# A change to a kernel

A Trainium2 kernel in raw Bass. Each change is traced through the code before it is run; then its result is given, and at the end why.

## The inputs

The reference program's inputs, by name, type and shape:

~~~text
x: float32 [2500, 256]
src: int32 [40000]
dst: int32 [40000]
edge_type_8: int32 [40000]
L0_gnn_W1: float32 [8, 256, 256]
L0_gnn_self_w1: float32 [256, 256]
L0_gnn_b1: float32 [256]
L0_gnn_W2: float32 [8, 256, 256]
L0_gnn_self_w2: float32 [256, 256]
L0_gnn_b2: float32 [256]
L0_ffn_gate_w: float32 [256, 8]
L0_ffn_gate_b: float32 [8]
L0_ffn_w1: float32 [8, 256, 1024]
L0_ffn_b1: float32 [8, 1024]
L0_ffn_w2: float32 [8, 1024, 256]
L0_ffn_b2: float32 [8, 256]
~~~

## The kernel

This version passes the check below. Parts that the changes do not touch are left out, as marked.

~~~python
from contextlib import ExitStack
import numpy as np
import concourse.bass as bass
from concourse import mybir
F32 = mybir.dt.float32
I32 = mybir.dt.int32
U32 = mybir.dt.uint32
ALU = mybir.AluOpType
ACT = mybir.ActivationFunctionType
AX = mybir.AxisListType
N, D, R, E = 2500, 256, 8, 40000
P = 125
NK = N // P
H = D // 128
TERMS = R + 1
CHUNKS = E // P
GROUP_CHUNKS = 16
GROUPS = CHUNKS // GROUP_CHUNKS
WIN = 16
KEYS = R * WIN
GROUP_WIN = 152
WINDOW_PASSES = -(-N // WIN)
NPAD = ((WINDOW_PASSES - 1) * WIN + GROUP_WIN + 127) // 128 * 128
EDGE_TILE, EDGE_TILES = 80, 4
RING = 16
HOTS = 8
OFFSETS = 8
SUMS = 4
STAGE = 8
STAGES = GROUP_CHUNKS // STAGE
SPAN = GROUP_WIN * R * H
SUMMED_CREDIT = RING + 1
ADDED_CREDIT = SUMMED_CREDIT + 1
W_STEPS = R * H * H
SELF_BLOCKS = 5
SELF_COLS = N // SELF_BLOCKS
EPS = 1e-5
EXPERTS, FF = 8, 1024
FT = FF // 128
CAP = -(-5 * N // (4 * EXPERTS))
SLOT_TILE, SLOT_TILES = 98, 4
SLOTS = SLOT_TILE * SLOT_TILES
assert RING == GROUP_CHUNKS and CAP <= SLOTS and GROUPS % 2 == 0 and RING % STAGE == 0 and GROUP_CHUNKS % RING == 0
B2_AT = EXPERTS * FT
GNN_AT = B2_AT + EXPERTS * H
BIASES = GNN_AT + 2 * H
NO_ROW = 8192
FLT_MAX = 3.4028234663852886e38
NAN_INF_TO = 10000.0
def w_steps_after(u):
    first, slots = 1, GROUP_CHUNKS - 3
    done = lambda v: min(W_STEPS, max(0, (v - first) * W_STEPS // slots))
    return range(done(u), done(u + 1))
def build(nc, io, out):
    with ExitStack() as ctx:
        def sb(name, shape, dt=F32):
            return ctx.enter_context(nc.sbuf_tensor(name, shape, dt))
        def sem(name):
            return ctx.enter_context(nc.semaphore(name))
        table = [nc.dram_tensor(f"table{l}", (N, D), F32, kind="Internal").ap() for l in range(2)]
        disp = nc.dram_tensor("dispatched", (EXPERTS * SLOTS, 2 * D), F32, kind="Internal").ap()
        slot_map = nc.dram_tensor("slot_map", (EXPERTS * SLOTS, 2), U32, kind="Internal").ap()
        rows = sb("rows", [P, NK, 2, D])
        f_rows, x_rows = rows[:, :, 0, :], rows[:, :, 1, :]
        cols = [sb(f"cols{i}", [128, H, NPAD]) for i in range(2)]
        accum = sb("accum", [128, 2 * SPAN])
        weights = [sb(f"weights{l}", [128, H, TERMS, D]) for l in range(2)]
        ring = sb("ring", [P, RING, D])
        hot = sb("hot", [P, HOTS, KEYS])
        ring_flat = ring[:, :, :].rearrange("p q d -> p (q d)")
        edges_i = ring_flat[:EDGE_TILE, 0:1500].bitcast(I32).rearrange("q (j t e) -> q j t e", j=3, t=EDGE_TILES)
        edges_f = ring_flat[:EDGE_TILE, 1500:3000].rearrange("q (j t e) -> q j t e", j=3, t=EDGE_TILES)
        edges_t = sb("edges_t", [P, 3, CHUNKS + GROUP_CHUNKS])
        spans = sb("spans", [EDGE_TILE, 2, EDGE_TILES])
        low, spread, place_in_group = (ring_flat[0:1, 3000 + i * CHUNKS:3000 + (i + 1) * CHUNKS] for i in range(3))
        first_start = sb("first_start", [1, CHUNKS])[:, :]
        flag = sb("flag", [1, 16])
        start_row = sb("start_row", [1, CHUNKS])
        off_f = sb("off_f", [1, CHUNKS])
        off_i = sb("off_i", [1, CHUNKS], I32)
        base_i = sb("base_i", [1, GROUPS], I32)
        passes_i = sb("passes_i", [1, 1], I32)
        key = sb("key", [P, CHUNKS + HOTS])
# ... lines 84 to 118 left out
        def slot_tiles(flat, at):
            return flat[:SLOT_TILE, at:at + SLOT_TILES * D].rearrange("p (j d) -> p j d", j=SLOT_TILES)
# ... lines 121 to 127 left out
        bank = [ctx.enter_context(nc.psum_tensor(f"bank{i}", [128, 512], F32)) for i in range(8)]
        chunk_sum = [bank[4 + i][:, 0:H * KEYS].rearrange("p (h k) -> p h k", h=H) for i in range(SUMS)]
        edges_in, gate_in, bias_in = sem("edges_in"), sem("gate_in"), sem("bias_in")
        x_in = [sem(f"x_in{i}") for i in range(4)]
        weights_in = [sem("weights_in0"), sem("weights_in1")]
        consts = sem("consts")
        dve_consts = sem("dve_consts")
# ... lines 135 to 146 left out
        L = []
        for l in range(2):
            s = lambda name: sem(f"{name}_{l}")
            L.append(dict(
                table_in=s("table_in"), rows_out=s("rows_out"), starts=s("starts"), starts_wide=s("starts_wide"),
                keyed=s("keyed"), staged=s("staged"), slot=[s(f"slot{q}") for q in range(RING)],
                hot=s("hot"), summed=s("summed"), added=s("added"), zeroed=s("zeroed"), w_done=s("w_done"),
                w_added=s("w_added"), self_done=s("self_done"), self_out=s("self_out"), cols_in=s("cols_in"),
                complete=s("complete"), relu=s("relu"), back=s("back"), back_a=s("back_a"), back_v=s("back_v"),
                claimed=s("claimed")))
        logits_done, scores_ready, exps_ready = sem("logits_done"), sem("scores_ready"), sem("exps_ready")
        totals_ready, before_ready = sem("totals_ready"), sem("before_ready")
        slots_ready, info_ready = sem("slots_ready"), sem("info_ready")
        pair = lambda name: [sem(f"{name}0"), sem(f"{name}1")]
        ew1_in, ew2_in, slot_rows_in, slot_res_in, info_in = map(
            pair, ("ew1_in", "ew2_in", "slot_rows_in", "slot_res_in", "info_in"))
        slots_turned, slot_cols_v, slot_cols_a = sem("slots_turned"), sem("slot_cols_v"), sem("slot_cols_a")
        mid_done, mid_a, mid_v = sem("mid_done"), sem("mid_a"), sem("mid_v")
        y_done, y_cols_in = sem("y_done"), sem("y_cols_in")
        y_turned, y_scaled, y_range, y_result, y_sent = (
            sem("y_turned"), sem("y_scaled"), sem("y_range"), sem("y_result"), pair("y_sent"))
        def passes_of(eng):
            eng.wait_ge(passes_ready, 1)
            return eng.value_load(passes_i[0:1, 0:1], min_val=1, max_val=WINDOW_PASSES)
        def strided_cols(buf, h, k0, nk):
            return buf[:, h, 0:N].rearrange("c (p k) -> c k p", k=NK)[:, k0:k0 + nk, :]
        block = ctx.enter_context(nc.Block())
        @block.sync
        def _(sp):
            x_v = io["x"].rearrange("(p k) d -> p k d", k=NK)
            for i in range(4):
                sp.dma_start(x_rows[:, 5 * i:5 * i + 5, :], x_v[:, 5 * i:5 * i + 5, :]).then_inc(x_in[i], 16)
            sp.dma_start(bias_rows[0:B2_AT, :], io["L0_ffn_b1"].rearrange("e (t c) -> (e t) c", c=128))\
              .then_inc(bias_in, 16)
            sp.dma_start(bias_rows[B2_AT:GNN_AT, :], io["L0_ffn_b2"].rearrange("e (h c) -> (e h) c", c=128))\
              .then_inc(bias_in, 16)
            for l in range(2):
                at = GNN_AT + H * l
                sp.dma_start(bias_rows[at:at + H, :], io[f"L0_gnn_b{l + 1}"].rearrange("(h c) -> h c", c=128))\
                  .then_inc(bias_in, 16)
            def load_weights(l):
                for h in range(H):
                    sp.dma_start(weights[l][:, h, 0:R, :],
                                 io[f"L0_gnn_W{l + 1}"][:, h * 128:h * 128 + 128, :].rearrange("r c o -> c r o"))\
                      .then_inc(weights_in[l], 16)
                    sp.dma_start(weights[l][:, h, R, :], io[f"L0_gnn_self_w{l + 1}"][h * 128:h * 128 + 128, :])\
                      .then_inc(weights_in[l], 16)
            t_v = table[0].rearrange("(p k) d -> p k d", k=NK)
            for i in range(5):
# ... lines 196 to 216 left out
            def load_w1(e, v):
                sp.dma_start(ew1[v], io["L0_ffn_w1"][bass.ds(e, 1), :, :].rearrange("a (h c) f -> c (a h) f", c=128))\
                  .then_inc(ew1_in[v], 16)
            def load_w2(e, v):
                sp.dma_start(ew2[v], io["L0_ffn_w2"][bass.ds(e, 1), :, :].rearrange("a (t c) d -> c (a t) d", c=128))\
                  .then_inc(ew2_in[v], 16)
            def slot_part(e, part):
                return disp[bass.ds(e * SLOTS, SLOTS), part * D:(part + 1) * D].rearrange(
                    "(p j) d -> p j d", j=SLOT_TILES)
            def load_info(e, v):
                sp.dma_start(slot_info[v][:, :, :], slot_map[bass.ds(e * SLOTS, SLOTS), :].rearrange(
                    "(p j) w -> p j w", j=SLOT_TILES)).then_inc(info_in[v], 16)
# ... lines 229 to 256 left out
        def _(pool):
# ... lines 258 to 275 left out
            def normalise(nth):
                pool.wait_ge(norm_ready, nth)
                for k in range(3, NK, 4):
                    pool.tensor_scalar(f_rows[:, k, :], x_rows[:, k, :], ln[:, 0, k:k + 1], ln[:, 4, k:k + 1],
                                       ALU.subtract, ALU.mult).then_inc(rows_ready_p, 1)
            normalise(1)
            for l in range(2):
                S = L[l]
                passes = passes_of(pool)
                with pool.Fori(0, passes) as k:
                    with pool.Fori(0, GROUPS) as g:
                        for u in range(GROUP_CHUNKS):
                            q = u % RING
                            if u % STAGE == 0:
                                pool.wait_ge(S["staged"], k * (GROUPS * STAGES) + g * STAGES + (u // STAGE + 1))
                                pool.wait_ge(S["summed"],
                                             k * CHUNKS + g * GROUP_CHUNKS + (u + STAGE + SUMMED_CREDIT - RING))
                                pool.sem_inc(S["claimed"], 1)
                                pool.wait_ge(S["table_in"], 5 * 16)
                            pool.indirect_dma_start(
                                ring[:, q, :], None, table[l],
                                bass.IndirectOffsetOnAxis(ap=stage[:, u // STAGE, u % STAGE:u % STAGE + 1], axis=0),
                            ).then_inc(S["slot"][q], 16)
            normalise(2)
            def to_slots(dest, source, done):
                for k in range(NK):
                    pool.indirect_dma_start(
                        dest, bass.IndirectOffsetOnAxis(ap=slot_to[:, k:k + 1], axis=0), source(k), None,
                        bounds_check=EXPERTS * SLOTS - 1, oob_is_err=False).then_inc(done, 16)
            pool.wait_ge(disp_zero, (2 * EXPERTS + 1) * 16)
            pool.wait_ge(slots_ready, 1)
# ... lines 307 to 309 left out
            for k in range(NK):
                pool.indirect_dma_start(
                    out, bass.IndirectOffsetOnAxis(ap=token_over[:, k:k + 1], axis=0), x_rows[:, k, :], None,
                    bounds_check=N - 1, oob_is_err=False).then_inc(over_out, 16)
            def send(half, v):
                e = half * 2 + v
# ... lines 316 to 323 left out
                for j in range(SLOT_TILES):
                    pool.indirect_dma_start(
                        out, bass.IndirectOffsetOnAxis(ap=slot_info[v][:, j, 0:1], axis=0), y_out[v][:, j, :], None,
                        bounds_check=N - 1, oob_is_err=False).then_inc(y_sent[v], 16)
            with pool.Fori(0, EXPERTS // 2) as half:
                for v in range(2):
# ... lines 330 to 334 left out
        def _(act):
            for j, name in enumerate(("dst", "edge_type_8", "src")):
                act.dma_start(edges_i[:, j, :, :],
                              io[name].rearrange("(t q e) -> q t e", q=EDGE_TILE, e=P)).then_inc(edges_in, 16)
            act.wait_ge(edges_in, 3 * 16)
            for j in range(3):
                nc.scalar.activation(edges_f[:, j], edges_i[:, j], ACT.Copy).then_inc(edges_as_f, 1)
            act.wait_ge(edges_turned, 3)
            nc.scalar.activation(edges_t[:, 0, 0:CHUNKS], bank[4][:P, 0:CHUNKS], ACT.Copy).then_inc(edges_copied, 1)
            nc.scalar.activation(edges_t[:, 1, 0:CHUNKS], bank[5][:P, 0:CHUNKS], ACT.Copy, scale=float(WIN), bias=1.0)\
                .then_inc(edges_copied, 1)
            nc.scalar.activation(edges_t[:, 2, CHUNKS:], bank[6][:P, 0:GROUP_CHUNKS], ACT.Copy)
            nc.scalar.activation(edges_t[:, 2, 0:CHUNKS], bank[6][:P, 0:CHUNKS], ACT.Copy).then_inc(edges_copied, 1)
            act.drain()
            def stage_indices(l, c, s):
                nc.scalar.activation(stage[:, s, :], edges_t[:, 2, bass.ds(c, STAGE)], ACT.Copy)\
                    .then_inc(L[l]["staged"], 1)
            def clear_accum(l, odd):
                nc.scalar.activation(
                    accum[:, bass.ds(odd * SPAN, SPAN)].rearrange("c (a b) -> c a b", b=GROUP_WIN),
                    zeros[:, None, 0:GROUP_WIN].to_broadcast([128, R * H, GROUP_WIN]), ACT.Copy)\
                    .then_inc(L[l]["zeroed"], 1)
            for s in range(STAGES):
                stage_indices(0, s * STAGE, s)
            act.wait_ge(consts, 1)
            clear_accum(0, 0)
            act.wait_ge(bias_turned, 1)
            nc.scalar.activation(bias_cols[:, :], bank[3][:, 0:BIASES], ACT.Copy)\
                .then_inc(bias_copied, 1)
            act.wait_ge(var_ready, 1)
            nc.scalar.activation(ln[:, 3, :], ln[:, 2, :], ACT.Sqrt).then_inc(std_ready, 1)
            def turned_out(first, count, per, dest):
                for i in range(count):
                    act.wait_ge(turned, first + i + 1)
                    nc.scalar.activation(dest(i), bank[4 + (first + i) % 4][:, 0:4 * per]
                                         .rearrange("c (k p) -> c k p", k=4), ACT.Copy).then_inc(turned_used, 1)
            def dest_cols(buf):
                return lambda i: strided_cols(buf, i % H, 4 * (i // H), 4)
            turned_out(0, 5 * H, P, dest_cols(cols[0]))
            for l in range(2):
                S = L[l]
                act.wait_ge(bias_copied, 1)
                at = GNN_AT + H * l
                for i in range(SELF_BLOCKS * H):
                    b, h = i // H, i % H
                    act.wait_ge(S["self_done"], i + 1)
                    nc.scalar.activation(cols[1 - l][:, h, b * SELF_COLS:(b + 1) * SELF_COLS],
                                         bank[4 + i % 4][:, 0:SELF_COLS], ACT.Identity,
                                         bias=bias_cols[:, at + h:at + h + 1]).then_inc(S["self_out"], 1)
                passes = passes_of(act)
                with act.Fori(0, passes) as k:
                    with act.Fori(0, GROUPS) as g:
                        for s in range(STAGES):
                            act.wait_ge(S["slot"][(s + 1) * STAGE - 1], k * (GROUPS * 16) + g * 16 + 16)
                            stage_indices(l, g * GROUP_CHUNKS + (GROUP_CHUNKS + s * STAGE), s)
                        act.wait_ge(S["w_done"], k * (GROUPS * H) + g * H + 2 * H)
                        clear_accum(l, (g + 1) % 2)
                if l == 0:
                    for i in range(0, NK // 2, 2):
                        act.wait_ge(S["back"], i + 1)
                        nc.scalar.activation(f_rows[:, 2 * i:2 * i + 2, :],
                                             bank[4 + i % 4][:P, :].rearrange("p (k d) -> p k d", k=2), ACT.Relu)\
                            .then_inc(S["back_a"], 1)
                    for s in range(STAGES):
                        stage_indices(1, s * STAGE, s)
                    clear_accum(1, 0)
                    act.wait_ge(S["back"], NK // 2)
                    nc.scalar.activation(cols[1][:, 1, 0:N], cols[1][:, 1, 0:N], ACT.Relu).then_inc(S["relu"], 1)
            act.drain().then_inc(clears_done, 1)
            act.wait_ge(var_ready, 2)
            nc.scalar.activation(ln[:, 3, :], ln[:, 2, :], ACT.Sqrt).then_inc(std_ready, 1)
            turned_out(5 * H, 5 * H, P, dest_cols(cols[1]))
            act.wait_ge(scores_ready, 1)
            nc.scalar.activation(lg[:, 1], lg[:, 0], ACT.Exp).then_inc(exps_ready, 1)
            def expert(half, v, first):
                e = half * 2 + v
                act.wait_ge(slots_turned, e * H + 2)
                nc.scalar.activation(slot_cols[v][:, 1, :], bank[5][:, 0:SLOTS], ACT.Copy).then_inc(slot_cols_a, 1)
                for t in range(0, FT, 2):
                    act.wait_ge(mid_done, e * FT + (t + 1))
                    nc.scalar.activation(hmid[v][:, t, :], bank[0][:, 0:SLOTS], ACT.Relu,
                                         bias=bias_cols[:, bass.ds(e * FT + t, 1)]).then_inc(mid_a, 1)
                if not first:
                    scale(half - (1 - v), 1 - v)
                for h in range(H):
                    act.wait_ge(y_done, e * H + (h + 1))
                    nc.scalar.activation(y_cols[v][:, h, :], bank[6 + h][:, 0:SLOTS], ACT.Identity,
                                         bias=bias_cols[:, bass.ds(B2_AT + e * H + h, 1)]).then_inc(y_cols_in, 1)
            def scale(half, v):
                e = half * 2 + v
                act.wait_ge(info_in[v], half * 16 + 16)
                for j in range(SLOT_TILES):
                    act.wait_ge(y_turned, e * 2 + (j // 2 + 1))
                    nc.scalar.activation(y_raw[v][:, j, :], bank[2 + j // 2][:SLOT_TILE, j % 2 * D:(j % 2 + 1) * D],
                                         ACT.Copy, scale=slot_info[v][:, j, 1:2].bitcast(F32)).then_inc(y_scaled, 1)
            expert(0, 0, True)
            expert(0, 1, False)
            with act.Fori(1, EXPERTS // 2) as half:
# ... lines 433 to 436 left out
        def _(pe):
            pe.wait_ge(consts, 1)
            for j in range(3):
                pe.wait_ge(edges_as_f, j + 1)
                for t in range(EDGE_TILES):
                    last = nc.tensor.transpose(bank[4 + j][:P, t * EDGE_TILE:(t + 1) * EDGE_TILE], edges_f[:, j, t, :],
                                               ident[0:EDGE_TILE, 0:EDGE_TILE])
                last.then_inc(edges_turned, 1)
            pe.wait_ge(spans_done, 1)
            for m in range(2):
                for t in range(EDGE_TILES):
                    last = nc.tensor.matmul(bank[m][0:1, t * EDGE_TILE:(t + 1) * EDGE_TILE], spans[:, m, t:t + 1],
                                            ident[0:EDGE_TILE, 0:EDGE_TILE], start=True, stop=True)
            last.then_inc(spans_turned, 1)
            pe.wait_ge(bias_in, 4 * 16)
            nc.tensor.transpose(bank[3][:, 0:BIASES], bias_rows[:, :], ident[0:BIASES, 0:BIASES])\
                .then_inc(bias_turned, 1)
            def turn_rows(first, rows, ready):
                for i in range(5 * H):
                    k0, h, n = 4 * (i // H), i % H, first + i
                    pe.wait_ge(rows_ready, ready * (NK // 4 * 3) + k0 // 4 * 3 + 3)
                    pe.wait_ge(rows_ready_p, ready * (NK // 4) + k0 // 4 + 1)
                    if i >= 4:
                        pe.wait_ge(turned_used, n - 3)
                    for j in range(4):
                        last = nc.tensor.transpose(bank[4 + n % 4][:, j * P:(j + 1) * P],
                                                   rows[:, k0 + j, h * 128:(h + 1) * 128], ident[0:P, 0:P])
                    last.then_inc(turned, 1)
            pe.wait_ge(edges_copied, 3)
            turn_rows(0, f_rows, 0)
            for l in range(2):
                S = L[l]
                pe.sem_inc(S["summed"], SUMMED_CREDIT)
                pe.sem_inc(S["w_done"], 2 * H)
                feats = cols[l]
                if l == 0:
                    pe.wait_ge(turned_used, 5 * H)
                else:
                    pe.wait_ge(L[0]["relu"], 2)
                    pe.wait_ge(L[0]["back_a"], 5)
                    pe.wait_ge(L[0]["back_v"], 5)
                pe.wait_ge(weights_in[l], 2 * H * 16)
                for i in range(SELF_BLOCKS * H):
                    b, ho = i // H, i % H
                    if i >= 4:
                        pe.wait_ge(S["self_out"], i - 3)
                    for h in range(H):
                        last = nc.tensor.matmul(bank[4 + i % 4][:, 0:SELF_COLS],
                                                weights[l][:, h, R, ho * 128:(ho + 1) * 128],
                                                feats[:, h, b * SELF_COLS:(b + 1) * SELF_COLS],
                                                start=(h == 0), stop=(h == H - 1))
                    last.then_inc(S["self_done"], 1)
                pe.wait_ge(S["self_out"], SELF_BLOCKS * H)
                def weight_step(k, g, w):
                    ho, r, h = w // (R * H), w % (R * H) // H, w % H
                    if w == 0:
                        pe.wait_ge(S["added"], k * CHUNKS + g * GROUP_CHUNKS + ADDED_CREDIT)
                    if r == h == 0:
                        pe.wait_ge(S["w_added"], k * (GROUPS * H) + (g - 1) * H + (ho + 1))
                    at = ((g - 1) % 2) * SPAN + (h * R + r) * GROUP_WIN
                    ins = nc.tensor.matmul(bank[2 + ho][:, 0:GROUP_WIN], weights[l][:, h, r, ho * 128:(ho + 1) * 128],
                                           accum[:, bass.ds(at, GROUP_WIN)],
                                           start=(r == h == 0), stop=(w % (R * H) == R * H - 1))
                    if w % (R * H) == R * H - 1:
                        ins.then_inc(S["w_done"], 1)
                def group(k, g, first=False):
                    chunks = pe.snap(k * CHUNKS + g * GROUP_CHUNKS)
                    hots = pe.snap(k * (CHUNKS + HOTS) + g * GROUP_CHUNKS)
                    gathers = pe.snap(k * (GROUPS * 16) + g * 16)
                    for u in range(GROUP_CHUNKS):
                        q = u % RING
                        pe.wait_ge(S["slot"][q], gathers + 16)
                        pe.wait_ge(S["hot"], hots + (u + 1))
                        pe.wait_ge(S["added"], chunks + (u + ADDED_CREDIT - SUMS + 1))
                        for h in range(H):
                            last = nc.tensor.matmul(chunk_sum[u % SUMS][:, h, :], ring[:, q, h * 128:(h + 1) * 128],
                                                    hot[:, u % HOTS, :], start=True, stop=True)
                        last.then_inc(S["summed"], 1)
                        if not first:
                            for w in w_steps_after(u):
                                weight_step(k, g, w)
                passes = passes_of(pe)
                with pe.Fori(0, passes) as k:
                    pe.wait_ge(S["starts"], k + 1)
                    nc.tensor.matmul(bank[0][:P, 0:CHUNKS], ones[0:1, 0:P], start_row[0:1, :], start=True, stop=True)\
                        .then_inc(S["starts_wide"], 1)
                    group(k, 0, first=True)
                    with pe.Fori(1, GROUPS) as g:
                        group(k, g)
                    for w in range(W_STEPS):
                        weight_step(k, GROUPS, w)
                res = cols[1 - l]
                pe.wait_ge(S["complete"], 1)
                for i in range(NK // 2):
                    if i >= 4:
                        if l == 0 and i % 2 == 0:
                            pe.wait_ge(S["back_a"], (i - 4) // 2 + 1)
                        elif l == 0:
                            pe.wait_ge(S["back_v"], (i - 4) // 2 + 1)
                        else:
                            pe.wait_ge(S["back_v"], i - 3)
                    for j in range(4):
                        k0, h = 2 * i + j // H, j % H
                        last = nc.tensor.transpose(bank[4 + i % 4][:P, j * 128:(j + 1) * 128],
                                                   strided_cols(res, h, k0, 1)[:, 0, :], ident[:, :])
                    last.then_inc(S["back"], 1)
            pe.wait_ge(L[1]["back_v"], NK // 2)
            turn_rows(5 * H, f_rows, 1)
            pe.wait_ge(turned_used, 2 * 5 * H)
            pe.wait_ge(gate_in, 2 * 16)
            for k in range(NK):
                for h in range(H):
                    last = nc.tensor.matmul(bank[2][:P, k * EXPERTS:(k + 1) * EXPERTS],
                                            strided_cols(cols[1], h, k, 1)[:, 0, :], gate_w[:, h, :],
                                            start=(h == 0), stop=(h == H - 1))
            last.then_inc(logits_done, 1)
            pe.wait_ge(totals_ready, 1)
            nc.tensor.matmul(bank[3][:P, 0:EXPERTS], tri[:, :], counts[:, :, NK - 1], start=True, stop=True)\
                .then_inc(before_ready, 1)
            def turn_slots(half, v):
                e = half * 2 + v
                pe.wait_ge(slot_rows_in[v], half * 16 + 16)
                for h in range(H):
                    pe.wait_ge(slot_cols_a if h else slot_cols_v, e + 1)
                    for j in range(SLOT_TILES):
                        last = nc.tensor.transpose(bank[4 + h][:, j * SLOT_TILE:(j + 1) * SLOT_TILE],
                                                   slot_rows[v][:, j, h * 128:(h + 1) * 128],
                                                   ident[0:SLOT_TILE, 0:SLOT_TILE])
                    last.then_inc(slots_turned, 1)
            def turn_back(half, v):
                e = half * 2 + v
                pe.wait_ge(y_cols_in, e * H + H)
                if not (isinstance(e, int) and e == 0):
                    pe.wait_ge(y_scaled, e * SLOT_TILES)
                for j in range(SLOT_TILES):
                    for h in range(H):
                        at = j % 2 * D + h * 128
                        last = nc.tensor.transpose(bank[2 + j // 2][:SLOT_TILE, at:at + 128],
                                                   y_cols[v][:, h, j * SLOT_TILE:(j + 1) * SLOT_TILE], ident[:, :])
                    if j % 2:
                        last.then_inc(y_turned, 1)
            def expert(half, v, first=False, last_one=False):
                e = half * 2 + v
                pe.wait_ge(slot_cols_v, e + 2)
                pe.wait_ge(slot_cols_a, e + 2)
                pe.wait_ge(ew1_in[v], half * 16 + 16)
                for t in range(FT):
                    pe.wait_ge(mid_v if t % 2 else mid_a, e * (FT // 2) + (t // 2 + 1))
                    for h in range(H):
                        last = nc.tensor.matmul(bank[t % 2][:, 0:SLOTS], ew1[v][:, h, t * 128:(t + 1) * 128],
                                                slot_cols[v][:, h, :], start=(h == 0), stop=(h == H - 1))
                    last.then_inc(mid_done, 1)
                if not first:
                    turn_back(half - (1 - v), 1 - v)
# ... lines 591 to 595 left out
                for ho in range(H):
                    if not first:
                        pe.wait_ge(y_cols_in, e * H)
                    for t in range(FT):
                        last = nc.tensor.matmul(bank[6 + ho][:, 0:SLOTS], ew2[v][:, t, ho * 128:(ho + 1) * 128],
                                                hmid[v][:, t, :], start=(t == 0), stop=(t == FT - 1))
                    last.then_inc(y_done, 1)
            turn_slots(0, 0)
            expert(0, 0, first=True)
# ... lines 605 to 612 left out
        def _(dve):
            V = nc.vector
# ... lines 615 to 621 left out
            def layer_norm(nth, arrived):
# ... lines 623 to 646 left out
                for k in range(NK):
                    if k % 4 != 3:
                        V.tensor_scalar(f_rows[:, k, :], x_rows[:, k, :], ln[:, 0, k:k + 1], ln[:, 4, k:k + 1],
                                        ALU.subtract, ALU.mult).then_inc(rows_ready, 1)
            layer_norm(1, lambda k: dve.wait_ge(x_in[k // 5], 16))
            dve.wait_ge(spans_turned, 1)
            V.tensor_copy(low, bank[0][0:1, 0:CHUNKS])
            def by_group(v):
                return v.rearrange("a (g c) -> a g c", c=GROUP_CHUNKS)
            def of_first(v):
                return by_group(v)[:, :, 0:1].to_broadcast([1, GROUPS, GROUP_CHUNKS])
# ... lines 658 to 679 left out
            for l in range(2):
                S = L[l]
# ... lines 682 to 685 left out
                def windows(k):
                    dve.drain()
                    V.tensor_scalar(start_row[:, :], first_start, moved, None, ALU.add).then_inc(S["starts"], 1)
                    dve.drain()
                    V.tensor_tensor(moved, moved, step, ALU.add)
                    V.tensor_tensor(by_group(off_f[:, :]), by_group(start_row[:, :]), of_first(start_row[:, :]),
                                    ALU.subtract)
                    V.tensor_copy(base_i[:, :], by_group(start_row[:, :])[:, :, 0])
                    dve.drain()
                    V.tensor_copy(off_i[:, :], off_f[:, :])
                    dve.wait_ge(edges_copied, 3)
                    dve.wait_ge(S["starts_wide"], k + 1)
                    V.tensor_tensor(key_t[:, 0, :], edges_t[:, 0, 0:CHUNKS], bank[0][:P, 0:CHUNKS], ALU.subtract)
                    dve.drain()
                    V.tensor_tensor(key_t[:, 1, :], key_t[:, 0, :], edges_t[:, 1, 0:CHUNKS], ALU.add)
                    V.tensor_scalar(key_t[:, 2, :], key_t[:, 0, :], 0.0, None, ALU.is_ge)
                    dve.drain()
                    V.scalar_tensor_tensor(key_t[:, 2, :], key_t[:, 0, :], float(WIN), key_t[:, 2, :],
                                           ALU.is_lt, ALU.mult)
                    dve.drain()
                    V.tensor_tensor(key_t[:, 1, :], key_t[:, 1, :], key_t[:, 2, :], ALU.mult)
                    dve.drain()
                    V.tensor_scalar(key[:, 0:CHUNKS], key_t[:, 1, :], -1.0, None, ALU.add)
                    dve.drain()
                def one_hot(c, u):
                    V.tensor_scalar(hot[:, u % HOTS, :], key_iota[:, :], key[:, bass.ds(c, 1)],
                                    None, ALU.is_equal).then_inc(S["hot"], 1)
                def add_chunk(chunks, buf, off, u):
                    at = accum[:, bass.ds(buf, SPAN)].rearrange("c (h r n) -> c h r n", h=H, r=R)\
                        [:, :, :, bass.ds(off, WIN)]
                    dve.wait_ge(S["summed"], chunks + (u + SUMMED_CREDIT + 1))
                    dve.wait_ge(S["added"], chunks + (u + ADDED_CREDIT))
                    V.tensor_tensor(at, chunk_sum[u % SUMS].rearrange("c h (r n) -> c h r n", r=R), at, ALU.add)\
                        .then_inc(S["added"], 1)
                def add_weighted(k, g, ho):
                    base = dve.value_load(base_i[0:1, bass.ds(g - 1, 1)], min_val=0, max_val=NPAD - GROUP_WIN)
                    at = res[:, ho, bass.ds(base, GROUP_WIN)]
                    dve.wait_ge(S["w_done"], k * (GROUPS * H) + g * H + (ho + 3))
                    dve.wait_ge(S["w_added"], k * (GROUPS * H) + g * H + ho)
                    V.tensor_tensor(at, bank[2 + ho][:, 0:GROUP_WIN], at, ALU.add).then_inc(S["w_added"], 1)
                def group(k, g, first=False):
                    chunks = dve.snap(k * CHUNKS + g * GROUP_CHUNKS)
                    column = dve.snap(g * GROUP_CHUNKS)
                    buf = dve.snap((g % 2) * SPAN)
                    for u in range(GROUP_CHUNKS):
                        if u % OFFSETS == 0:
                            dve.load(off_regs, off_i[0:1, bass.ds(column + u, OFFSETS)])
                            offs = [dve.snap(r, min_val=0, max_val=GROUP_WIN - WIN) for r in off_regs]
                        if u == 0:
                            dve.wait_ge(S["zeroed"], k * GROUPS + g + 1)
                        add_chunk(chunks, buf, offs[u % OFFSETS], u)
                        one_hot(column + (u + HOTS), u)
                        if not first and u in (GROUP_CHUNKS // 2 + 1, GROUP_CHUNKS - 1):
                            add_weighted(k, g, int(u == GROUP_CHUNKS - 1))
                passes = passes_of(dve)
                dve.wait_ge(S["self_out"], SELF_BLOCKS * H)
                with dve.Fori(0, passes) as k:
                    windows(k)
                    for u in range(HOTS):
                        one_hot(u, u)
                    group(k, 0, first=True)
                    with dve.Fori(1, GROUPS) as g:
                        group(k, g)
                    for ho in range(H):
                        add_weighted(k, GROUPS, ho)
                dve.drain().then_inc(S["complete"], 1)
                if l == 0:
                    for i in range(1, NK // 2, 2):
                        dve.wait_ge(S["back"], i + 1)
                        V.tensor_scalar(f_rows[:, 2 * i:2 * i + 2, :],
                                        bank[4 + i % 4][:P, :].rearrange("p (k d) -> p k d", k=2), 0.0, None, ALU.max)\
                            .then_inc(S["back_v"], 1)
                    dve.wait_ge(S["back"], NK // 2)
                    V.tensor_scalar(res[:, 0, 0:N], res[:, 0, 0:N], 0.0, None, ALU.max).then_inc(S["relu"], 1)
                else:
                    for i in range(NK // 2):
                        dve.wait_ge(S["back"], i + 1)
                        V.tensor_tensor(x_rows[:, 2 * i:2 * i + 2, :], x_rows[:, 2 * i:2 * i + 2, :],
                                        bank[4 + i % 4][:P, :].rearrange("p (k d) -> p k d", k=2), ALU.add)\
                            .then_inc(S["back_v"], 1)
            layer_norm(2, lambda k: dve.wait_ge(L[1]["back_v"], k // 2 + 1))
            wide = [P, NK, EXPERTS]
            dve.wait_ge(logits_done, 1)
            dve.wait_ge(gate_in, 2 * 16)
            V.tensor_tensor(lg[:, 0], bank[2][:P, 0:NK * EXPERTS].rearrange("p (k e) -> p k e", k=NK),
                            gate_b[:, None, :].to_broadcast(wide), ALU.add)
            dve.drain()
            V.tensor_reduce(tok[:, 0, :], lg[:, 0], AX.X, ALU.max)
            dve.drain()
            V.tensor_tensor(lg[:, 0], lg[:, 0], tok[:, 0, :, None].to_broadcast(wide), ALU.subtract)\
                .then_inc(scores_ready, 1)
            dve.wait_ge(exps_ready, 1)
# ... lines 778 to 780 left out
            dve.drain()
            V.tensor_tensor(lg[:, 2], lg[:, 1], tok[:, 2, :, None].to_broadcast(wide), ALU.mult)
            dve.drain()
            best = tok[:, 3, :]
            V.tensor_reduce(best, lg[:, 2], AX.X, ALU.max)
            dve.drain()
            V.tensor_tensor(lg[:, 3], lg[:, 2], tok[:, 3, :, None].to_broadcast(wide), ALU.is_equal)
            dve.drain()
            V.scalar_tensor_tensor(lg[:, 0], e_iota[:, None, :].to_broadcast(wide), float(-EXPERTS), lg[:, 3],
                                   ALU.add, ALU.mult)
            dve.drain()
# ... lines 792 to 800 left out
            for e in range(EXPERTS):
                last = V.tensor_tensor_scan(counts[:, e, :], picked[:, e, :], zeros[:P, 0:NK], 0.0, ALU.add, ALU.add)
            last.then_inc(totals_ready, 1)
            dve.wait_ge(before_ready, 1)
            place = lg[:, 1].rearrange("p k e -> p (k e)").rearrange("p (e k) -> p e k", e=EXPERTS)
# ... lines 806 to 832 left out
            def result(half, v):
# ... lines 834 to 844 left out
                V.tensor_tensor(y_out[v], y_out[v], slot_res[v], ALU.add).then_inc(y_result, 1)
            def expert(half, v, first):
                e = half * 2 + v
                dve.wait_ge(slots_turned, e * H + 1)
                V.tensor_copy(slot_cols[v][:, 0, :], bank[4][:, 0:SLOTS]).then_inc(slot_cols_v, 1)
                for t in range(1, FT, 2):
                    dve.wait_ge(mid_done, e * FT + (t + 1))
                    V.tensor_scalar(hmid[v][:, t, :], bank[1][:, 0:SLOTS],
                                    bias_cols[:, bass.ds(e * FT + t, 1)], 0.0, ALU.add, ALU.max).then_inc(mid_v, 1)
                if not first:
                    result(half - (1 - v), 1 - v)
# ... lines 856 to 863 left out
INPUTS = ["x", "src", "dst", "edge_type_8", "L0_gnn_W1", "L0_gnn_self_w1", "L0_gnn_b1", "L0_gnn_W2",
          "L0_gnn_self_w2", "L0_gnn_b2", "L0_ffn_gate_w", "L0_ffn_gate_b", "L0_ffn_w1", "L0_ffn_b1",
          "L0_ffn_w2", "L0_ffn_b2"]
SHAPES = {"x": (N, D), "src": (E,), "dst": (E,), "edge_type_8": (E,),
# ... lines 868 to 871 left out
def declare(nc):
    io = {n: nc.dram_tensor(f"in_{n}", SHAPES[n], I32 if n in ("src", "dst", "edge_type_8") else F32,
                            kind="ExternalInput").ap() for n in INPUTS}
    build(nc, io, nc.dram_tensor("out", (N, D), F32, kind="ExternalOutput").ap())
def kernel(**inputs):
    import concourse.bacc as bacc
    from concourse.bass_utils import run_bass_kernel_spmd
    nc = bacc.Bacc("TRN2", target_bir_lowering=False, num_devices=1)
    declare(nc)
    arrays = {f"in_{n}": np.ascontiguousarray(inputs[n]) for n in INPUTS}
    return run_bass_kernel_spmd(nc, [arrays], core_ids=[0]).results[0]["out"]
~~~

## The check

Each version is built for the chip and then run in the instruction-level simulator with its race detector on. The run must end, and the outputs must be finite and agree with the reference within bounds. A version can fail by a data race, a semaphore race, a deadlock, NaN or inf, wrong values, a read of memory that it has not written, or a refusal by the build. The simulator fills memory that was never written with NaN and refuses most reads of bytes that still belong to an earlier tile. The race detector takes semaphore waits and drains, with what follows from them, as order. Queue order serves between TensorE's matmuls and transposes, except in the row-tile case below; on another engine it does not order a compute instruction's write after an earlier compute instruction's read, whatever the distance. It also counts as data races, when nothing orders them, two engines on one PSUM bank and 32-partition quadrant, reads included; two matmuls from different row tiles of one tiling mode into one bank and quadrant; and two Pool instructions in which different Q7 cores both read or both write the same 16 partitions, the cores being counted from each operand's start partition. A wait on an engine's compute instruction covers its earlier compute instructions. Most reads of SBUF or PSUM bytes last written under another tensor's name are refused, padding included.

## Change 1, to the kernel above

~~~diff
--- before.py
+++ after.py
@@ -34,12 +34,14 @@
 W_STEPS = R * H * H
 SELF_BLOCKS = 5
 SELF_COLS = N // SELF_BLOCKS
+SELF_AT = 4
 EPS = 1e-5
 EXPERTS, FF = 8, 1024
 FT = FF // 128
 CAP = -(-5 * N // (4 * EXPERTS))
 SLOT_TILE, SLOT_TILES = 98, 4
 SLOTS = SLOT_TILE * SLOT_TILES
+assert SELF_AT + SELF_BLOCKS * H <= GROUP_CHUNKS
 assert RING == GROUP_CHUNKS and CAP <= SLOTS and GROUPS % 2 == 0 and RING % STAGE == 0 and GROUP_CHUNKS % RING == 0
 B2_AT = EXPERTS * FT
 GNN_AT = B2_AT + EXPERTS * H
@@ -165,6 +167,8 @@
         y_done, y_cols_in = sem("y_done"), sem("y_cols_in")
         y_turned, y_scaled, y_range, y_result, y_sent = (
             sem("y_turned"), sem("y_scaled"), sem("y_range"), sem("y_result"), pair("y_sent"))
+        def in_register(eng, value):
+            return value if isinstance(value, int) else eng.snap(value)
         def passes_of(eng):
             eng.wait_ge(passes_ready, 1)
             return eng.value_load(passes_i[0:1, 0:1], min_val=1, max_val=WINDOW_PASSES)
@@ -373,22 +377,27 @@
             turned_out(0, 5 * H, P, dest_cols(cols[0]))
             for l in range(2):
                 S = L[l]
+                def ahead(k, g):
+                    for s in range(STAGES):
+                        act.wait_ge(S["slot"][(s + 1) * STAGE - 1], k * (GROUPS * 16) + g * 16 + 16)
+                        stage_indices(l, g * GROUP_CHUNKS + (GROUP_CHUNKS + s * STAGE), s)
+                    act.wait_ge(S["w_done"], k * (GROUPS * H) + g * H + 2 * H)
+                    clear_accum(l, (g + 1) % 2)
+                passes = passes_of(act)
+                ahead(0, 0)
                 act.wait_ge(bias_copied, 1)
                 at = GNN_AT + H * l
                 for i in range(SELF_BLOCKS * H):
                     b, h = i // H, i % H
                     act.wait_ge(S["self_done"], i + 1)
                     nc.scalar.activation(cols[1 - l][:, h, b * SELF_COLS:(b + 1) * SELF_COLS],
-                                         bank[4 + i % 4][:, 0:SELF_COLS], ACT.Identity,
+                                         bank[2 + i % 2][:, 0:SELF_COLS], ACT.Identity,
                                          bias=bias_cols[:, at + h:at + h + 1]).then_inc(S["self_out"], 1)
-                passes = passes_of(act)
-                with act.Fori(0, passes) as k:
+                with act.Fori(1, GROUPS) as g:
+                    ahead(0, g)
+                with act.Fori(1, passes) as k:
                     with act.Fori(0, GROUPS) as g:
-                        for s in range(STAGES):
-                            act.wait_ge(S["slot"][(s + 1) * STAGE - 1], k * (GROUPS * 16) + g * 16 + 16)
-                            stage_indices(l, g * GROUP_CHUNKS + (GROUP_CHUNKS + s * STAGE), s)
-                        act.wait_ge(S["w_done"], k * (GROUPS * H) + g * H + 2 * H)
-                        clear_accum(l, (g + 1) % 2)
+                        ahead(k, g)
                 if l == 0:
                     for i in range(0, NK // 2, 2):
                         act.wait_ge(S["back"], i + 1)
@@ -475,18 +484,16 @@
                     pe.wait_ge(L[0]["relu"], 2)
                     pe.wait_ge(L[0]["back_a"], 5)
                     pe.wait_ge(L[0]["back_v"], 5)
-                pe.wait_ge(weights_in[l], 2 * H * 16)
-                for i in range(SELF_BLOCKS * H):
+                def self_step(i):
                     b, ho = i // H, i % H
-                    if i >= 4:
-                        pe.wait_ge(S["self_out"], i - 3)
+                    if i >= 2:
+                        pe.wait_ge(S["self_out"], i - 1)
                     for h in range(H):
-                        last = nc.tensor.matmul(bank[4 + i % 4][:, 0:SELF_COLS],
+                        last = nc.tensor.matmul(bank[2 + i % 2][:, 0:SELF_COLS],
                                                 weights[l][:, h, R, ho * 128:(ho + 1) * 128],
                                                 feats[:, h, b * SELF_COLS:(b + 1) * SELF_COLS],
                                                 start=(h == 0), stop=(h == H - 1))
                     last.then_inc(S["self_done"], 1)
-                pe.wait_ge(S["self_out"], SELF_BLOCKS * H)
                 def weight_step(k, g, w):
                     ho, r, h = w // (R * H), w % (R * H) // H, w % H
                     if w == 0:
@@ -499,10 +506,10 @@
                                            start=(r == h == 0), stop=(w % (R * H) == R * H - 1))
                     if w % (R * H) == R * H - 1:
                         ins.then_inc(S["w_done"], 1)
-                def group(k, g, first=False):
-                    chunks = pe.snap(k * CHUNKS + g * GROUP_CHUNKS)
-                    hots = pe.snap(k * (CHUNKS + HOTS) + g * GROUP_CHUNKS)
-                    gathers = pe.snap(k * (GROUPS * 16) + g * 16)
+                def group(k, g, between=lambda u: None):
+                    chunks = in_register(pe, k * CHUNKS + g * GROUP_CHUNKS)
+                    hots = in_register(pe, k * (CHUNKS + HOTS) + g * GROUP_CHUNKS)
+                    gathers = in_register(pe, k * (GROUPS * 16) + g * 16)
                     for u in range(GROUP_CHUNKS):
                         q = u % RING
                         pe.wait_ge(S["slot"][q], gathers + 16)
@@ -512,19 +519,28 @@
                             last = nc.tensor.matmul(chunk_sum[u % SUMS][:, h, :], ring[:, q, h * 128:(h + 1) * 128],
                                                     hot[:, u % HOTS, :], start=True, stop=True)
                         last.then_inc(S["summed"], 1)
-                        if not first:
-                            for w in w_steps_after(u):
-                                weight_step(k, g, w)
-                passes = passes_of(pe)
-                with pe.Fori(0, passes) as k:
+                        between(u)
+                def self_steps(u):
+                    if u == SELF_AT:
+                        pe.wait_ge(weights_in[l], 2 * H * 16)
+                    if SELF_AT <= u < SELF_AT + SELF_BLOCKS * H:
+                        self_step(u - SELF_AT)
+                def one_pass(k, between=lambda u: None):
                     pe.wait_ge(S["starts"], k + 1)
                     nc.tensor.matmul(bank[0][:P, 0:CHUNKS], ones[0:1, 0:P], start_row[0:1, :], start=True, stop=True)\
                         .then_inc(S["starts_wide"], 1)
-                    group(k, 0, first=True)
+                    group(k, 0, between)
                     with pe.Fori(1, GROUPS) as g:
-                        group(k, g)
+                        def weight_steps(u):
+                            for w in w_steps_after(u):
+                                weight_step(k, g, w)
+                        group(k, g, weight_steps)
                     for w in range(W_STEPS):
                         weight_step(k, GROUPS, w)
+                passes = passes_of(pe)
+                one_pass(0, self_steps)
+                with pe.Fori(1, passes) as k:
+                    one_pass(k)
                 res = cols[1 - l]
                 pe.wait_ge(S["complete"], 1)
                 for i in range(NK // 2):
@@ -724,9 +740,9 @@
                     dve.wait_ge(S["w_added"], k * (GROUPS * H) + g * H + ho)
                     V.tensor_tensor(at, bank[2 + ho][:, 0:GROUP_WIN], at, ALU.add).then_inc(S["w_added"], 1)
                 def group(k, g, first=False):
-                    chunks = dve.snap(k * CHUNKS + g * GROUP_CHUNKS)
-                    column = dve.snap(g * GROUP_CHUNKS)
-                    buf = dve.snap((g % 2) * SPAN)
+                    chunks = in_register(dve, k * CHUNKS + g * GROUP_CHUNKS)
+                    column = in_register(dve, g * GROUP_CHUNKS)
+                    buf = in_register(dve, (g % 2) * SPAN)
                     for u in range(GROUP_CHUNKS):
                         if u % OFFSETS == 0:
                             dve.load(off_regs, off_i[0:1, bass.ds(column + u, OFFSETS)])
@@ -738,16 +754,20 @@
                         if not first and u in (GROUP_CHUNKS // 2 + 1, GROUP_CHUNKS - 1):
                             add_weighted(k, g, int(u == GROUP_CHUNKS - 1))
                 passes = passes_of(dve)
-                dve.wait_ge(S["self_out"], SELF_BLOCKS * H)
-                with dve.Fori(0, passes) as k:
+                def one_pass(k):
                     windows(k)
                     for u in range(HOTS):
                         one_hot(u, u)
                     group(k, 0, first=True)
+                    if isinstance(k, int):
+                        dve.wait_ge(S["self_out"], SELF_BLOCKS * H)
                     with dve.Fori(1, GROUPS) as g:
                         group(k, g)
                     for ho in range(H):
                         add_weighted(k, GROUPS, ho)
+                one_pass(0)
+                with dve.Fori(1, passes) as k:
+                    one_pass(k)
                 dve.drain().then_inc(S["complete"], 1)
                 if l == 0:
                     for i in range(1, NK // 2, 2):
~~~

### Trace

1. Hunks in order.
   - Constants: SELF_AT = 4, with an assert that 4 + 10 <= 16.
   - A helper `in_register`.
   - ACT: `ahead(k, g)` holds the old loop body. `ahead(0, 0)` now precedes the self copies. The self copies read bank[2 + i % 2] instead of bank[4 + i % 4]. Loops are peeled to (0, 1..19) and (1.., 0..19).
   - PE: self matmuls move to banks 2 and 3 with wait `self_out >= i - 1`. The block wait `pe.wait_ge(S["self_out"], SELF_BLOCKS * H)` is removed. Self steps run inside group 0 of pass 0 at u = 4..13. Pass 0 is peeled.
   - DVE: `in_register`, pass 0 peeled, and the `self_out >= 10` wait moved after group(0, 0).

2. Constants. N/P = 20, H = 2, CHUNKS = 320, GROUPS = 20, SELF_BLOCKS * H = 10, so the assert gives 14 <= 16. SELF_COLS = 500 fp32 = 2000 bytes, inside one 2 KiB bank. With k = 0, `in_register` returns plain ints for group 0. These ints go to wait values and `bass.ds`, which already took ints in `one_hot(u, u)`. For g a loop variable the value is snapped as before. Operands stay legal: fp32 matmul into PSUM, ACT reading PSUM.

3. Can ACT block before the self copies? `ahead(0, 0)` waits slot[7] >= 16 and slot[15] >= 16, then w_done >= 4. Pool's gathers for group 0 need staged >= 1 and 2 (given by the two initial `stage_indices`) and summed >= 9 and 17, both met by PE's credit of 17. w_done >= 4 is PE's credit 2 * H. PE reaches group 0 and, at u = 4, waits weights and issues self steps 0 and 1 freely. Step 2 needs self_out >= 1, which ACT gives after `ahead(0, 0)`. In layer 1, table_in depends on rows that ACT already produced before its l = 1 turn; the SP side of that is in omitted lines. No cycle appears in the printed code.

4. Does the early clear of accum half 1 collide? In layer 1, half 1 was last read by weight_step(k, 20, w) of layer 0 ((20 - 1) % 2 = 1). ACT has since waited on `back` to 10, whose transposes follow those matmuls, and on nothing weaker. DVE's adds in layer 0 precede `complete`, which PE awaited before `back`. Ordered.

5. Previous users of banks 2 and 3. In layer 0, bank 3 held the bias transpose. ACT copied it out before its turned_out copies, and PE waits turned_used >= 10 before the layer. In layer 1, bank 2 + ho was last read by DVE's add_weighted. PE waits relu >= 2 and back_v >= 5, later DVE work. Both orders hold. Chunk sums in banks 4..7 follow turned_used >= 10 or back_a/back_v >= 5, so removing the block wait costs nothing there, since the self results no longer live in those banks.

6. Self reuse inside group 0. Step i = 2 (bank 2) waits self_out >= 1, so ACT's read of i = 0 is done. Step i = 8, after chunk u = 12, waits >= 7. Step i = 9, after u = 13, waits >= 8. Among themselves the self steps are ordered. PE thus knows only of reads i = 0..7. Read i = 8 of bank 2 (self_out 9) and read i = 9 of bank 3 (self_out 10) are still open when group 0 ends.

7. Who next writes bank 2? weight_step(0, 1, 0), in group 1. w_steps_after: done(1) = 0, done(2) = 32 // 13 = 2, so w = 0 and 1 come after chunk u = 1. Is ACT's read i = 8 ordered before it? Take each PE wait up to there.
   - slot[0], slot[1] >= 32: Pool's group 1 gathers need staged >= 3, which comes from `ahead(0, 0)`, before the self copies on ACT. They also need summed >= 16 + 8 + 17 - 16 = 25, a PE count. Self copies i = 8 and i = 9 are not behind them.
   - hot >= 17 and 18: DVE makes 8 first, then 16 in group 0, total 24, all before its self_out wait.
   - added >= 16 + 15 = 31 and 32: group 0 adds.
   - At w = 0: added >= 0 + 16 + 18 = 34. The first add waits for 18, so the credit is 18, and 34 is group 0's sixteenth add. DVE's `wait_ge(S["self_out"], 10)` comes after that add.
   - At w = 0: w_added >= 0 + 0 + 1. The first add_weighted itself waits for 2, so the credit, whose line is omitted, must already supply 2.

   None of these carries self_out 9.

8. When does the order return? PE's chunk u in group 1 waits added >= 16 + u + 15. The value 35, the first add after DVE's self_out wait, is required at u = 4. Weight steps after u = 1, 2, 3 are w = 0..6, all in bank 2 (ho = 0 covers w = 0..15). Bank 3 starts at w = 16: done(7) = 192 // 13 = 14 and done(8) = 224 // 13 = 17, so after u = 7, past u = 4. Bank 3 is closed by that chain; bank 2 is not. ACT reads all 128 partitions and columns 0..499 of bank 2, while PE writes columns 0..151 there. The Trainium skill's PSUM page says TensorE writing and ScalarE reading one bank and quadrant together is a collision, to be guarded by a semaphore. Here even the same bytes are touched.

9. Could ACT's later waits order it from the other side? ACT waits w_done >= 6 only in `ahead(0, 1)`, after its reads. That makes ACT follow PE, not PE follow ACT's reads. PE's own queue order says nothing of ACT.

10. Remaining places. DVE's add into `res` comes in add_weighted, after the self_out >= 10 wait, so cols[1 - l] is safe. `windows(0)` before that wait touches start_row, key and bank 0 only, whose PE readers in layer 0 precede `back`. Stage entries are rewritten after the slot waits. Counts for k >= 1 are unchanged. `Fori(1, passes)` has an empty range when passes = 1; the Trainium skill does not say how the builder handles this.

11. Weighing. No build refusal and no cycle was found. The fault certain in the order graph, in both layers, is weight_step(0, 1, 0) overwriting bank 2 with nothing ordering it after ACT's copy of self block i = 8. A lagging ACT would also give wrong bias sums, but the detector should report the unordered pair first. The forecast is a data race on PSUM bank 2.

Verdict before the run: it fails with a data race (chance of passing: 7 in 100).

### Result

The version failed with a data race.

~~~text
PsumBankConflict: PSUM bank conflict (core 0): PE WRITE(bank2) and the earlier Activation READ(bank2) both use PSUM bank 2, partitions 0-31, and nothing orders them: the earlier instruction is Activation instruction #37 and engine PE is only synchronized with Activation instructions through #36.
Prior Instruction I-765 : ACT Activation wait:S[self_done_0]>=9 out=[dt.float32@cols1_set+2000:[[5376, 128], [1, 500]]] in=[dt.float32@bank2_set:[[512, 128], [1, 500]], dt.float32@bias_cols_set+80:[[84, 128], [1, 1]], 1, 0] func=ActivationFunctionType.Identity  update:S[self_out_0]++1
Current Instruction I-1533 :  PE Matmult out=[dt.float32@bank2_set:[[512, 128], [1, 152]]] in=[dt.float32@accum_set:R[PE_tmp_1531][[4864, 128], [1, 152]], dt.float32@weights0_set:[[4608, 128], [1, 128]]] start_tensor_calc=True stop_tensor_calc=False tile_size=(128, 128) tile_position=(0, 0) 
~~~

## Why change 1 failed

Another version passed the same check. Against the failing version:

~~~diff
--- before.py
+++ after.py
@@ -395,9 +395,10 @@
                                          bias=bias_cols[:, at + h:at + h + 1]).then_inc(S["self_out"], 1)
                 with act.Fori(1, GROUPS) as g:
                     ahead(0, g)
-                with act.Fori(1, passes) as k:
-                    with act.Fori(0, GROUPS) as g:
-                        ahead(k, g)
+                with act.If(passes > 1):
+                    with act.Fori(1, passes) as k:
+                        with act.Fori(0, GROUPS) as g:
+                            ahead(k, g)
                 if l == 0:
                     for i in range(0, NK // 2, 2):
                         act.wait_ge(S["back"], i + 1)
@@ -530,6 +531,8 @@
                     nc.tensor.matmul(bank[0][:P, 0:CHUNKS], ones[0:1, 0:P], start_row[0:1, :], start=True, stop=True)\
                         .then_inc(S["starts_wide"], 1)
                     group(k, 0, between)
+                    if isinstance(k, int):
+                        pe.wait_ge(S["self_out"], SELF_BLOCKS * H)
                     with pe.Fori(1, GROUPS) as g:
                         def weight_steps(u):
                             for w in w_steps_after(u):
@@ -539,8 +542,9 @@
                         weight_step(k, GROUPS, w)
                 passes = passes_of(pe)
                 one_pass(0, self_steps)
-                with pe.Fori(1, passes) as k:
-                    one_pass(k)
+                with pe.If(passes > 1):
+                    with pe.Fori(1, passes) as k:
+                        one_pass(k)
                 res = cols[1 - l]
                 pe.wait_ge(S["complete"], 1)
                 for i in range(NK // 2):
@@ -766,8 +770,9 @@
                     for ho in range(H):
                         add_weighted(k, GROUPS, ho)
                 one_pass(0)
-                with dve.Fori(1, passes) as k:
-                    one_pass(k)
+                with dve.If(passes > 1):
+                    with dve.Fori(1, passes) as k:
+                        one_pass(k)
                 dve.drain().then_inc(S["complete"], 1)
                 if l == 0:
                     for i in range(1, NK // 2, 2):
~~~

The change moves the self matmuls to `bank[2 + i % 2]`, which `weight_step` also writes through `bank[2 + ho]`. It also drops PE's `pe.wait_ge(S["self_out"], SELF_BLOCKS * H)`. The original kernel had that wait and kept the self results in banks 4 to 7.

The last self step, i = 9, waits only for self_out >= 8, which covers ACT's copies i = 0..7. I-765 waits self_done >= 9, so it is copy i = 8, reading bank 2. It is Activation #37, and PE is synchronized through #36.

In group 1, `w_steps_after(1)` is 0, 1. `weight_step(0, 1, 0)` waits added >= 34, group 0's sixteenth add. DVE waits for self_out >= 10 only after that add, so I-1533 writes bank 2 with nothing ordering it after I-765.

The repair's `pe.wait_ge(S["self_out"], SELF_BLOCKS * H)` after `group(k, 0, between)` makes PE wait for all ten copies before group 1. That is a real cure.

The deciding rule is in the message and in the Trainium skill's PSUM page: two engines on one bank and quadrant need order. By that page an actual overlap on a chip raises an error, and colliding reads mostly return wrong data. Here PE also overwrites columns 0..151 of the result. Whether ACT lags enough on a chip is not run.

The trace in hindsight. The forecast was right. Steps 6 and 7 decided it: PE knows reads 0..7 only, and added 34 precedes DVE's self_out wait. Step 8's recount holds: 35 is first required at u = 4, after w = 0..6.

Step 4 is false in "on nothing weaker": ACT also waits `back` at 1, 3, 5, 7 and 9 before 10. Its conclusion stands.

Step 10 is false in "touches start_row, key and bank 0 only": `windows` also writes `moved`, `off_f`, `base_i`, `off_i` and `key_t`.

Step 3 leaned on omitted SP lines and step 7 on an omitted w_added credit. The message confirms the open pair. It does not settle `Fori(1, passes)` with passes = 1; the passing version guards that with `If(passes > 1)`.

To carry over. When a change moves results into PSUM banks that a later phase reuses and drops the wait between the phases, check that the writer waits for the last reads, since a wait of i - 1 leaves the final two open.
